# A change to a kernel

A Trainium2 kernel in Tile. Each change is traced through the code before it is run; then its result is given, and at the end why.

## The inputs

From the reference program:

~~~python
kernel_name = 'mk_macaron_d2_jaxref_r8_d865b0'
~~~

The reference program's inputs, by name, type and shape:

~~~text
L0_attn_x: float32 [8, 256, 128]
L0_attn_Wq: float32 [128, 128]
L0_attn_Wk: float32 [128, 128]
L0_attn_Wv: float32 [128, 128]
L0_attn_Wo: float32 [128, 128]
L0_attn_Wbeta: float32 [16, 128]
L0_attn_rms_weight: float32 [128]
L0_ffn_gate_w: float32 [8, 128]
L0_ffn_gate_b: float32 [8]
L0_ffn_w1: float32 [8, 128, 512]
L0_ffn_b1: float32 [8, 512]
L0_ffn_w2: float32 [8, 512, 128]
L0_ffn_b2: float32 [8, 128]
L1_attn_w_qkv: float32 [128, 384]
L1_attn_w_out: float32 [128, 128]
L1_attn_b_out: float32 [128]
L1_attn_gamma: float32 [128]
L1_attn_beta: float32 [128]
L1_ffn_Wg: float32 [128, 8]
L1_ffn_W1: float32 [8, 128, 256]
L1_ffn_W2: float32 [8, 256, 128]
~~~

## The kernel

This version passes the check below. Parts that the changes do not touch are left out, as marked.

~~~python
from contextlib import ExitStack
import concourse.bass as bass
import concourse.tile as tile
from concourse.ap import dram_disjoint_views
from concourse import mybir
from concourse.masks import make_identity
from concourse._compat import with_exitstack
F32 = mybir.dt.float32
I32 = mybir.dt.int32
AF = mybir.ActivationFunctionType
ALU = mybir.AluOpType
AX = mybir.AxisListType
PSUM = bass.MemoryType.PSUM
DRAM = bass.MemoryType.DRAM
P = 128
B, S, D = 8, 256, 128
NH, HD = 16, 8
E = 8
SL = P // B
NT = S // SL
TB = 4
NB = NT // TB
BW = TB * P
CT = TB * SL
F0, F1 = 512, 256
CHUNKS = [(0, 4), (4, 4), (8, 4), (12, 2), (14, 2)]
CAP = B * S // E
EPS = 1e-5
QSCALE = 1.0 / HD**0.5
class Weave:
    def __init__(self):
        self.free = dict.fromkeys(("pe", "act", "dve", "pool", "sp"), 0.0)
        self.done = {}
        self.now = 0.0
        self.streams, self.at, self.nexts = [], [], []
    def also(self, engine, us, lag=0.2):
        self.free[engine] = max(self.now, self.free[engine]) + us
        return self.free[engine] + lag
    def mark(self, key, us=None):
        self.done[key] = self.now if us is None else us
    def spawn(self, stream):
        self.streams.append(stream)
        self.at.append(self.now)
        self.nexts.append(next(stream, None))
    def run(self, streams):
        for s in streams:
            self.spawn(s)
        streams, at, nexts = self.streams, self.at, self.nexts
        while any(n is not None for n in nexts):
            best = None
            for i, n in enumerate(nexts):
# ... lines 52 to 59 left out
                else:
                    continue
                if best is None or (start, at[i]) < best[:2]:
                    best = start, at[i], i
            start, _, i = best
            if nexts[i][0] in self.free:
                engine, us, lag = (*nexts[i], 0.2)[:3]
                self.free[engine] = start + us
                start += us + lag
# ... lines 69 to 71 left out
def kernel_body(ctx: ExitStack, tc: tile.TileContext, a: dict, out: bass.AP):
    nc = tc.nc
    act, dve, pe, pool = nc.scalar, nc.vector, nc.tensor, nc.gpsimd
    const = ctx.enter_context(tc.tile_pool(name="const", bufs=1))
    work = ctx.enter_context(tc.tile_pool(name="work", bufs=2))
    small = ctx.enter_context(tc.tile_pool(name="small", bufs=3))
    psum = {}
    x = const.tile([P, NT, D], F32, name="x")
    first = CHUNKS[0][1]
    nc.sync.dma_start(out=x[:, :first, :], in_=a["x"][:, :first, :])
    def load(name, cols, queue=nc.sync):
        t = const.tile([P, cols], F32, name=f"w_{name}")
        queue.dma_start(out=t, in_=a[name])
        return t
# ... lines 86 to 88 left out
    W1 = const.tile([D, E, F1], F32, name="w_W1")
    W2 = const.tile([P, E, F1 // P, D], F32, name="w_W2")
    ident = const.tile([P, P], F32, name="ident")
    make_identity(nc, ident)
    ones = const.tile([P, P], F32, name="ones")
    pool.memset(ones, 1.0)
    mean_col = const.tile([P, 1], F32, name="mean_col")
    pool.memset(mean_col, 1.0 / D)
    eps5 = const.tile([P, 1], F32, name="eps5")
    pool.memset(eps5, EPS)
    eps6 = const.tile([P, 1], F32, name="eps6")
    pool.memset(eps6, 1e-6)
    rev = const.tile([P, E], F32, name="rev")
    for e in range(E):
        pool.memset(rev[:, e : e + 1], float(E - e))
    earlier = const.tile([P, P], F32, name="earlier")
# ... lines 105 to 108 left out
    row = const.tile([P, 4], I32, name="row")
    pool.iota(row, pattern=[[0, 4]], base=0, channel_multiplier=1)
    col = const.tile([P, 4], I32, name="col")
    pool.iota(col, pattern=[[1, 4]], base=0, channel_multiplier=0)
    dve.tensor_scalar(row, row, 3, 3, ALU.logical_shift_right, ALU.bitwise_and)
    part = const.tile([P, 4], F32, name="part")
    dve.tensor_tensor(part, row, col, ALU.is_equal)
    dve.tensor_scalar(part, part, QSCALE, None, ALU.mult)
    x1 = const.tile([P, NT, D], F32, name="x1")
    zero = const.tile([P, 4 * D], F32, name="zero")
    pool.memset(zero, 0.0)
    rows0 = load("rows0", 5 * D + NH + 1, act)
    wqT, wkT, wvT, woT, b2 = (rows0[:, i * D : (i + 1) * D] for i in range(5))
    b2 = b2[:E, :]
    wbT, rms_w = rows0[:, 5 * D : 5 * D + NH], rows0[:, 5 * D + NH :]
    rows1 = const.tile([P, 7 * D + E], F32, name="w_rows1")
    wq1, wk1, wv1, w_out, b_out, gamma, beta = (rows1[:, i * D : (i + 1) * D] for i in range(7))
    Wg = rows1[:, 7 * D :]
    def slots_of(n):
        return (2 * n * P + E * (P - 1)) // P
    def bank(tag, bufs, shape, name):
        return psum["pool"].tile(shape, F32, tag=tag, name=name, bufs=bufs)
    def misc(shape, name):
        return bank("misc", psum["misc"], shape, name)
    def bc(t, n):
        return t.unsqueeze(len(t.shape)).to_broadcast([*t.shape, n])
    def bc_mid(t, n):
        return t.unsqueeze(1).to_broadcast([t.shape[0], n, t.shape[1]])
    def stats(src, n, name, space=small, tag=""):
        mv = space.tile([P, n, 2], F32, name=f"mv{name}", tag=f"mv{n}{tag}")
        for i in range(n):
            st = small.tile([P, 6], F32, name=f"st{name}_{i}", tag="st", bufs=4)
            dve.bn_stats(st, src[:, i, :])
            dve.bn_aggr(mv[:, i, :], st)
        rstd = space.tile([P, n], F32, name=f"rstd{name}", tag=f"rstd{n}{tag}")
        act.activation(rstd, mv[:, :, 1], AF.Sqrt, bias=eps5)
        rs = space.tile([P, n], F32, name=f"rs{name}", tag=f"rs{n}{tag}")
        dve.reciprocal(rs, rstd)
        return mv, rs
    def normalized(dst, src, n, name):
        mv, rs = stats(src, n, name)
        off = small.tile([P, n], F32, name=f"off{name}", tag=f"off{n}")
        dve.scalar_tensor_tensor(off, mv[:, :, 0], -1.0, rs, ALU.mult, ALU.mult)
        for i in range(n):
            act.activation(
                dst[:, i, :], src[:, i, :], AF.Identity, bias=off[:, i : i + 1], scale=rs[:, i : i + 1]
            )
    def softmax(lg, n, name, space=small, bufs=None):
        mx = space.tile([P, n], F32, name=f"mx{name}", tag=f"mx{n}", bufs=bufs)
        dve.tensor_reduce(mx, lg, AX.X, ALU.max)
        d = space.tile([P, n, E], F32, name=f"sd{name}", tag=f"sd{n}", bufs=bufs)
        dve.tensor_tensor(d, lg, bc(mx, E), ALU.subtract)
        ex = space.tile([P, n, E], F32, name=f"ex{name}", tag=f"ex{n}", bufs=bufs)
        act.activation(ex, d, AF.Exp)
        sm = space.tile([P, n], F32, name=f"sm{name}", tag=f"sm{n}", bufs=bufs)
        dve.tensor_reduce(sm, ex, AX.X, ALU.add)
        rc = space.tile([P, n], F32, name=f"rc{name}", tag=f"rc{n}", bufs=bufs)
        dve.reciprocal(rc, sm)
        p = space.tile([P, n, E], F32, name=f"p{name}", tag=f"p{n}", bufs=bufs)
        dve.tensor_tensor(p, ex, bc(rc, E), ALU.mult)
        return p
    def first_max(p, n, name, space=small, bufs=None, tag=""):
        mx = space.tile([P, n], F32, name=f"fm{name}", tag=f"fm{n}", bufs=bufs)
        dve.tensor_reduce(mx, p, AX.X, ALU.max)
        eq = space.tile([P, n, E], F32, name=f"fe{name}", tag=f"fe{n}", bufs=bufs)
        dve.tensor_tensor(eq, p, bc(mx, E), ALU.is_equal)
        rk = space.tile([P, n, E], F32, name=f"fr{name}", tag=f"fr{n}", bufs=bufs)
        dve.tensor_tensor(rk, eq, bc_mid(rev, n), ALU.mult)
        m2 = space.tile([P, n], F32, name=f"fn{name}", tag=f"fn{n}", bufs=bufs)
        dve.tensor_reduce(m2, rk, AX.X, ALU.max)
        oh = space.tile([P, n, E], F32, name=f"oh{name}", tag=f"oh{n}{tag}", bufs=bufs)
        dve.tensor_tensor(oh, rk, bc(m2, E), ALU.is_equal)
        half = space.tile([P, n], F32, name=f"fh{name}", tag=f"fh{n}{tag}", bufs=bufs)
        dve.tensor_scalar(half, mx, 0.5, None, ALU.mult)
        return oh, half
    def run(g):
        for _ in g:
            pass
    def layer0():
        engines = {getattr(mybir.EngineType, e) for e in ("PE", "Activation", "DVE", "Pool", "SP")}
        with tc.tile_pool(name="scan", bufs=2) as scan, tc.tile_pool(
            name="dram", bufs=2, space=DRAM
        ) as dram, tc.tile_pool(name="moe", bufs=2) as moe, tc.manual_schedule(engines=engines):
            layer0_parts(scan, dram, moe)
    def layer0_parts(scan, dram, moe):
        weave = Weave()
        also, mark = weave.also, weave.mark
        sync = nc.sync
        xd = dram.tile([B, S, D], F32, name="xd", tag="xd", bufs=1)
        n_f = F0 // P
        n_c = len(CHUNKS)
        tile_no = const.tile([P, slots_of(NT)], F32, name="tile_no")
# ... lines 201 to 205 left out
        calls = {("in", c): CHUNKS[c] for c in (0, 1)}
        t0 = CHUNKS[2][0]
        calls["in", 2] = t0, NT - t0
        for c in range(n_c):
            calls["out", c] = CHUNKS[c]
        is_sorted = {("in", 2)} | {("out", c) for c in range(3)}
        chosen = {}
        def layer_norm(dst, t0, n, name, tag):
            mv = small.tile([P, n, 2], F32, name=f"mv{name}", tag=f"mv{n}{tag}", bufs=1)
            yield "dve", 0.45 * n
            for i in range(n):
                st = small.tile([P, 6], F32, name=f"st{name}_{i}", tag="st", bufs=4)
                dve.bn_stats(st, x[:, t0 + i, :])
                dve.bn_aggr(mv[:, i, :], st)
            yield "act", 0.3
            rstd = small.tile([P, n], F32, name=f"rstd{name}", tag=f"rstd{n}{tag}", bufs=1)
            act.activation(rstd, mv[:, :, 1], AF.Sqrt, bias=eps5)
            yield "dve", 0.3
            rs = small.tile([P, n], F32, name=f"rs{name}", tag=f"rs{n}{tag}", bufs=1)
            dve.reciprocal(rs, rstd)
            off = small.tile([P, n], F32, name=f"off{name}", tag=f"off{n}{tag}", bufs=1)
            dve.scalar_tensor_tensor(off, mv[:, :, 0], -1.0, rs, ALU.mult, ALU.mult)
            yield "act", 0.3 * n
            for i in range(n):
                act.activation(
                    dst[:, i, :], x[:, t0 + i, :], AF.Identity, bias=off[:, i : i + 1],
                    scale=rs[:, i : i + 1],
                )
        def gates(key):
            t0, n = calls[key]
            name = "g" + "".join(map(str, key))
            def own(shape, tag, dt=F32):
                return moe.tile(shape, dt, name=f"{tag}{name}", tag=f"{tag}{n}", bufs=1)
            def kept(shape, tag):
                return moe.tile(shape, F32, name=f"{tag}{name}", tag=f"{tag}{n}k", bufs=2)
            xn = moe.tile([P, n, D], F32, name=f"xn{name}", tag=f"xn{n}", bufs=1)
            lg = own([P, n, E], "lg")
            yield from layer_norm(xn, t0, n, name, "g")
            xTs = []
            for g in range(0, n, TB):
# ... lines 246 to 251 left out
                xT = work.tile([P, m * P], F32, name=f"xT{name}_{g}", tag=f"xT{m}{key in is_sorted}")
# ... lines 253 to 278 left out
            dve.tensor_tensor(p, ex, bc(rc, E), ALU.mult)
            def best(p, k):
                mx = own([P, n], f"fm{k}")
                dve.tensor_reduce(mx, p, AX.X, ALU.max)
# ... lines 283 to 308 left out
            for g in range(0, n, TB):
# ... lines 310 to 315 left out
                gT = work.tile([E, BW], F32, name=f"gT{name}_{g}", tag="gT", bufs=1)
# ... lines 317 to 325 left out
        def route(key):
# ... lines 327 to 332 left out
            def own(shape, tag, dt=F32, bufs=1):
                return moe.tile(shape, dt, name=f"{tag}{name}", tag=f"{tag}{n}", bufs=bufs)
# ... lines 335 to 347 left out
            pe.matmul(pc[:, 0, :], lhsT=earlier, rhs=src[:, n - 1, :], start=True, stop=True)
            pe.matmul(pc[:, 1, :], lhsT=ones, rhs=src[:, n - 1, :], start=True, stop=True)
            yield "dve", 1.2
            ti = own([P, E], "ti", I32)
            dve.tensor_scalar(ti, pc[:, 1, :], float(P - 1), None, ALU.add)
            tj = own([P, E], "tj", I32)
            dve.tensor_scalar(tj, ti, 7, None, ALU.logical_shift_right)
            ends = [own([P, E], f"end{i}") for i in range(3)]
            prev = tj
            for i, s in enumerate((1, 2, 4)):
                dve.tensor_tensor(ends[i][:, s:], prev[:, s:], prev[:, : E - s], ALU.add)
                dve.tensor_copy(ends[i][:, :s], prev[:, :s])
                prev = ends[i]
            end = ends[2]
            base = own([P, E], "base")
            dve.tensor_tensor(base, end, tj, ALU.subtract)
            base2 = own([P, E], "base2")
            dve.scalar_tensor_tensor(base2, base, float(P), pc[:, 0, :], ALU.mult, ALU.add)
            yield "dve", 5 * t
            at = own([P, n, E], "at")
            dve.scalar_tensor_tensor(at, src, -1.0, bc_mid(base2, n), ALU.add, ALU.add)
            slots = []
            for i in range(2):
                sel = own([P, n, E], "sel")
                dve.tensor_tensor(sel, at, c["o"][i], ALU.mult)
                slot = moe.tile([P, n], I32, name=f"slot{name}_{i}", tag=f"slot{i}_{n}", bufs=2)
                with nc.allow_low_precision("whole numbers below 4096"):
                    dve.tensor_reduce(slot, sel, AX.X, ALU.add)
                slots.append(slot)
            yield "dve", 0.9
# ... lines 378 to 380 left out
            )
            te = own([P, nt], "te")
            dve.tensor_reduce(te, past, AX.X, ALU.add)
            tei = moe.tile([P, nt], I32, name=f"tei{name}", tag=f"tei{n}", bufs=2)
            dve.tensor_scalar(tei, te, float(E - 1), None, ALU.min)
            c.update(slots=slots, te=tei)
            mark(("expert", key))
            views = dram_disjoint_views(dram_of[key][0], 2 * n)
# ... lines 389 to 397 left out
        def dram_rows(i, nt):
            wide = -(-nt // 4) * 4
            rows = [
                nc.dram_tensor(f"rows_{i}_{k}", [m * P, D], F32, kind="Internal").ap()
                for k, m in enumerate((wide, nt))
            ]
            act.dma_start(
                out=rows[0].rearrange("(p r w) d -> p r (w d)", p=P, w=4),
                in_=zero.unsqueeze(1).to_broadcast([P, wide // 4, 4 * D]),
            )
            return rows
        WB = 5
        uses = []
        loaded = []
        released = [0]
        def ahead():
            while len(loaded) < min(len(uses), released[0] + WB):
# ... lines 415 to 417 left out
                w = moe.tile([P, F0 + F0 + n_f], F32, name=f"w{len(loaded)}", tag="w", bufs=WB)
# ... lines 419 to 429 left out
        def first(w, f):
            return w[:, f * P : (f + 1) * P]
        def second(w, f):
            return w[:, F0 + f * D : F0 + (f + 1) * D]
        def bias(w, f):
            return w[:, 2 * F0 + f : 2 * F0 + f + 1]
        taken = [0]
        results = [0]
        def take():
            taken[0] += 1
            return loaded[taken[0] - 1]
        banks = [0]
        def h_bank(name, shape):
            k = banks[0]
            if k >= 3:
                yield "emptied", k - 3
            banks[0] += 1
            return k, lambda: bank("h", 3, shape, name)
        def emptying(k, us, f):
            yield "act", us
            f()
            mark(("emptied", k))
        products = {}
        def dense(key):
# ... lines 454 to 458 left out
            for e in range(E + 1):
# ... lines 460 to 467 left out
                for f in range(n_f):
# ... lines 469 to 474 left out
                    if e < E:
                        ph = new()
                        pe.matmul(ph[:, : n * P], lhsT=first(w, f), rhs=xT, start=True, stop=True)
                        h = work.tile([P, BW], F32, name=f"h{name}_{e}_{f}", tag="h", bufs=2 * n_f)
                        def relu(h=h, ph=ph, w=w, f=f):
                            act.activation(h[:, : n * P], ph[:, : n * P], AF.Relu, bias=bias(w, f))
# ... lines 481 to 508 left out
        def experts(key):
# ... lines 510 to 515 left out
            def fetch(g):
                if g < len(groups):
                    t, m = groups[g]
                    xs = moe.tile([P, TB, D], F32, name=f"xs{name}_{t}", tag="xs", bufs=2)
                    sync.dma_start(
                        out=xs[:, :m], in_=rows[t * P : (t + m) * P].rearrange("(q p) d -> p q d", p=P)
                    )
                    sources[g] = xs, m
                    return also("sp", 0.4, 2.5)
            def turn(g):
                if g < len(groups):
                    k, new = yield from h_bank(f"pt{name}_{g}", [P, TB, P])
                    yield "pe", 0.6, 0.05
                    xs, m = sources.pop(g)
                    pt = new()
                    for i in range(m):
                        pe.transpose(pt[:, i, :], xs[:, i, :], ident)
                    xT = moe.tile([P, TB, P], F32, name=f"xT{name}_{g}", tag="xsT", bufs=2)
                    weave.spawn(emptying(k, 0.6, lambda: act.copy(xT[:, :m], pt[:, :m])))
                    turned[g] = xT, k
            def store(k, y, py, t, m):
                yield "act", 0.6
                act.copy(y[:, :m], py[:, :m])
                mark(("evicted", k))
                yield "sp", 0.4, 2.5
                t0 = t - m + 1
                sync.dma_start(
                    out=ys[t0 * P : (t + 1) * P].rearrange("(q p) d -> p q d", p=P), in_=y[:, :m]
                )
                if t == nt - 1:
                    mark(("computed", key))
            def second_of(t, w, h, py, k):
# ... lines 548 to 554 left out
                if t % TB == TB - 1 or t == nt - 1:
                    m = t % TB + 1
                    y = moe.tile([P, TB, D], F32, name=f"y{name}_{t}", tag="y")
# ... lines 558 to 564 left out
            for t in range(nt):
# ... lines 566 to 580 left out
                h = work.tile([P, n_f, P], F32, name=f"h{name}_{t}", tag="h", bufs=2 * n_f)
                for f in range(n_f):
                    pe.matmul(ph[:, f, :], lhsT=first(w, f), rhs=xT[:, t % TB, :], start=True, stop=True)
                def relu(h=h, ph=ph, w=w):
                    for f in range(n_f):
                        act.activation(h[:, f, :], ph[:, f, :], AF.Relu, bias=bias(w, f))
# ... lines 587 to 593 left out
        def combining(key, parts):
# ... lines 595 to 599 left out
            for j in range(2 * n + 3):
                if j < 2 * n:
                    yield "pool", 1.3, 0
                    y = moe.tile([P, D], F32, name=f"yg{name}_{j}", tag="yg", bufs=6)
# ... lines 604 to 623 left out
        states, prepared = {}, {}
        MB = 6
        def preparing():
            for c in range(n_c):
                yield "x", ("in", c)
                yield from prepare(c)
        def prepare(c):
# ... lines 631 to 633 left out
            xn = work.tile([P, TB, D], F32, name=f"xn{name}", tag="xn0", bufs=1)
# ... lines 635 to 640 left out
            xT = scan.tile([P, BW], F32, name=f"xT{name}", tag="xTs", bufs=1)
            act.copy(xT[:, :w], pt[:, :n].rearrange("p a b -> p (a b)"))
            def by_batch(t):
                return t.rearrange("p b (c s) -> p c b s", s=SL)
            stored = []
            for i, (wT, m, f) in enumerate(
                ((wkT, P, AF.Silu), (wvT, P, AF.Silu), (wqT, P, AF.Silu), (wbT, NH, AF.Sigmoid))
            ):
                yield "pe", 0.22 * n
                pp = bank("mp", 1, [m, BW], f"pp{name}_{i}")
                pe.matmul(pp[:, :w], lhsT=wT, rhs=xT[:, :w], start=True, stop=True)
                yield "act", 0.2 + 0.15 * n
                tag = f"sp{i % 2 if i < 3 else 3}"
                sp = scan.tile([m, BW], F32, name=f"sp{name}_{i}", tag=tag, bufs=1)
                sp = sp[:, :w].rearrange("m (b t) -> m b t", b=B)
                act.activation(by_batch(sp), pp[:, :w].rearrange("p (c b s) -> p c b s", b=B, s=SL), f)
                dt = dram.tile([B, m, ct], F32, name=f"dt{name}_{i}", tag=f"dt{i}_{ct}")
                sync.dma_start(out=dt.rearrange("b m t -> m b t"), in_=sp)
                stored.append((dt, also("sp", 0.4, 2.8)))
            got = []
            if c:
                yield "states", CHUNKS[c - 1][0]
            for i, (dt, when) in enumerate(stored):
                yield "until", when
                yield "sp", 0.4, 0
                if i < 3:
                    t = scan.tile([P, HD, CT], F32, name=f"t{name}_{i}", tag=f"t{i}", bufs=1)
                    sync.dma_start(
                        out=t[:, :, :ct], in_=dt.rearrange("b (n h) t -> (b n) h t", h=HD)
                    )
                    t = t[:, :, :ct]
                else:
                    t = scan.tile([P, CT], F32, name=f"bt{name}", tag="bt")[:, :ct]
                    sync.dma_start(out=t, in_=dt.rearrange("b n t -> (b n) t"))
                got.append((t, weave.now + 2.8))
            (k, at_k), (v, at_v), (q, at_q), (bt, at_b) = got
            inv = []
            for i, (t, when) in enumerate(((k, at_k), (q, at_q))):
                yield "until", when
                yield "act", 0.2 + 0.14 * n
                sq = scan.tile([P, CT, HD], F32, name=f"sq{name}_{i}", tag="sq", bufs=1)[:, :ct]
                act.activation(sq.rearrange("p t h -> p h t"), t, AF.Square)
                yield "dve", 0.25 + 0.14 * n
                ss = small.tile([P, CT], F32, name=f"ss{name}_{i}", tag="ss")[:, :ct]
                dve.tensor_reduce(ss, sq, AX.X, ALU.add)
                sm = small.tile([P, CT], F32, name=f"sm{name}_{i}", tag="ssm")[:, :ct]
                dve.tensor_scalar(sm, ss, 1e-30, None, ALU.max)
                yield "act", 0.3
                nr = small.tile([P, CT], F32, name=f"nr{name}_{i}", tag="nr")[:, :ct]
                act.activation(nr, sm, AF.Sqrt)
                yield "dve", 0.3
                ne = small.tile([P, CT], F32, name=f"ne{name}_{i}", tag="ne")[:, :ct]
                dve.tensor_scalar(ne, nr, 1e-6, None, ALU.add)
                ri = small.tile([P, CT], F32, name=f"ri{name}_{i}", tag="ri")[:, :ct]
                dve.reciprocal(ri, ne)
                inv.append(ri)
            yield "until", at_b
# ... lines 698 to 700 left out
            kn = scan.tile([P, CT, HD + 1], F32, name=f"kn{name}", tag="kn")[:, :ct]
            dve.memset(kn[:, :, HD : HD + 1], -1.0)
            dve.tensor_tensor(kn[:, :, :HD], k.rearrange("p h t -> p t h"), bc(inv[0], HD), ALU.mult)
            yield "dve", 0.1 + 0.14 * n
            kb = scan.tile([P, CT, HD], F32, name=f"kb{name}", tag="kb")[:, :ct]
            dve.scalar_tensor_tensor(kb, kn[:, :, :HD], -1.0, bc(bt, HD), ALU.mult, ALU.mult)
            yield "dve", 0.1 + 0.2 * n
            qn = scan.tile([P, CT, HD], F32, name=f"qn{name}", tag="qn")[:, :ct]
            dve.tensor_tensor(qn, q.rearrange("p h t -> p t h"), bc(inv[1], HD), ALU.mult)
            prepared[c] = (qn, kn, kb, v)
            for i in range(n):
# ... lines 712 to 714 left out
                M = scan.tile([P, SL, HD, HD + 1], F32, name=f"M{name}_{i}", tag="M", bufs=MB)
                vs = v.rearrange("p h t -> p t h")[:, i * SL + 1 : min((i + 1) * SL + 1, ct)]
                act.copy(M[:, : vs.shape[1], :, HD], vs)
                states[t0 + i] = M
                mark(("room", t0 + i))
        def scanning():
            last = None
            for c in range(n_c):
                yield "room", CHUNKS[c][0]
                last = yield from steps(c, last)
        def steps(c, last):
            t0, n = CHUNKS[c]
            ct = n * SL
            _, kn, kb, v = prepared[c]
            end = small.tile([P, HD, HD], F32, name=f"end{c}", tag="end", bufs=2)
            def M(t):
                return states[t0 + t // SL][:, t % SL] if t < ct else end
            yield "dve", 1.2
            if c == 0:
                dve.memset(M(0)[:, :, :HD], 0.0)
            else:
                dve.tensor_copy(M(0)[:, :, :HD], last)
            def e_of(t, mk):
                e = small.tile([P, HD], F32, name=f"e{c}_{t}", tag="e")
                dve.tensor_reduce(e, mk, AX.X, ALU.add)
                return e
            def mk_of(t, name):
                mk = small.tile([P, HD, HD + 1], F32, name=f"mk{c}_{name}", tag="mk")
                dve.tensor_tensor(mk, M(t), bc_mid(kn[:, t + 1], HD), ALU.mult)
                return mk
            m0 = small.tile([P, HD, HD], F32, name=f"m0{c}", tag="u")
            dve.tensor_tensor(m0, M(0)[:, :, :HD], bc_mid(kn[:, 0, :HD], HD), ALU.mult)
            mk = mk_of(0, 0)
            m0k = e_of("m", m0)
            r = small.tile([P, HD], F32, name=f"r{c}_0", tag="r")
            dve.tensor_tensor(r, m0k, v[:, :, 0], ALU.subtract)
            for t in range(ct):
                if t and t % SL == SL - 1 and t + 1 < ct:
                    yield "room", t0 + t // SL + 1
                yield "dve", 0.74, 0.05
                more = t + 1 < ct
                if more:
                    rk = small.tile([P, HD], F32, name=f"rk{c}_{t}", tag="rk")
                    dot = small.tile([P, 1], F32, name=f"dot{c}_{t}", tag="dot")
                    dve.tensor_tensor_reduce(
                        rk, r, kn[:, t + 1, :HD], 1.0, 0.0, ALU.mult, ALU.add, dot
                    )
                u = small.tile([P, HD, HD], F32, name=f"u{c}_{t}", tag="u")
                dve.tensor_tensor(u, bc(kb[:, t], HD), bc_mid(r, HD), ALU.mult)
                if more:
                    e = e_of(t, mk)
                dve.tensor_tensor(M(t + 1)[:, :, :HD], M(t)[:, :, :HD], u, ALU.add)
                if more:
                    r = small.tile([P, HD], F32, name=f"r{c}_{t + 1}", tag="r")
                    dve.scalar_tensor_tensor(r, kb[:, t], dot, e, ALU.mult, ALU.add)
                if t + 2 < ct:
                    mk = mk_of(t + 1, t + 1)
                if t % SL == SL - 1:
                    mark(("states", t0 + t // SL))
            return end
        def finishing():
            for c in range(n_c):
                yield from finish(c)
        def finish(c):
# ... lines 779 to 781 left out
            o = scan.tile([P, BW], F32, name=f"o{name}", tag="o", bufs=1)
            o = o[:, : n * P].rearrange("p (d t) -> p d t", d=HD)
            for i in range(n):
                yield "states", t0 + i
                yield "dve", 1.15
                qn = prepared[c][0]
                M = states.pop(t0 + i)
                ts = slice(i * SL, (i + 1) * SL)
                qm = scan.tile([P, SL, HD, HD], F32, name=f"qm{name}_{i}", tag="qm")
# ... lines 791 to 798 left out
            prepared.pop(c)
            yield "sp", 0.4, 2.8
            do = dram.tile([P, HD, ct], F32, name=f"do{name}", tag=f"do{ct}")
            sync.dma_start(out=do, in_=o)
            yield "sp", 0.4, 2.8
            ot = scan.tile([P, BW], F32, name=f"ot{name}", tag="ot", bufs=1)
# ... lines 805 to 807 left out
            oT = scan.tile([P, TB, B, SL], F32, name=f"oT{name}", tag="oT", bufs=1)
            act.copy(oT[:, :n], ot.rearrange("p b (c s) -> p c b s", s=SL))
            yield "act", 0.2 + 0.13 * n
            o2 = scan.tile([P, TB, B, SL], F32, name=f"o2{name}", tag="o2", bufs=1)
# ... lines 812 to 820 left out
            rm = small.tile([P, TB], F32, name=f"rm{name}", tag="rm")[:, :n]
# ... lines 822 to 830 left out
            ri = small.tile([P, TB], F32, name=f"ri{name}", tag="rmi")[:, :n]
# ... lines 832 to 839 left out
        def routing():
            for key in calls:
                if key[0] == "out":
                    yield "finished", key[1]
                    if key[1] > 1:
                        yield "x", ("out", key[1] - 2)
                yield from gates(key)
        def tensor():
            for key in calls:
                yield from experts(key) if key in is_sorted else dense(key)
        def adds():
            for key in calls:
                if key not in is_sorted:
                    yield from adding(key)
        def combines():
            for key in calls:
                if key == ("in", 2):
                    yield from combining(
                        key, [(("in", c), sum(CHUNKS[c]) - 1) for c in range(2, n_c)]
                    )
                elif key in is_sorted:
                    yield from combining(key, [(key, sum(CHUNKS[key[1]]) - 1)])
        def moving():
# ... lines 863 to 868 left out
            for c, (t0, n) in enumerate(CHUNKS):
# ... lines 870 to 876 left out
                half, rest = divmod(t0 + n, NT // 2)
                if rest == 0:
                    yield "sp", 0.4, 2.5
                    half -= 1
                    sync.dma_start(
                        out=x1.rearrange("p (b q) d -> p q b d", q=2)[:, half],
                        in_=xd[:, half * P : (half + 1) * P, :].rearrange("b s d -> s b d"),
                    )
        for key, (_, n) in calls.items():
# ... lines 886 to 889 left out
    def choose(p, name, own, made):
        def total(t, n, tag):
            s = own.tile([P, n], F32, name=f"cs{name}{tag}", tag=f"cs{n}", bufs=2)
            dve.tensor_reduce(s, t.rearrange("p c k -> p k c"), AX.X, ALU.add)
            yield
            pc = misc([P, n], f"pc{name}{tag}")
            pe.matmul(pc, lhsT=ones, rhs=s, start=True, stop=True)
            return pc
        thr = own.tile([P, E], F32, name=f"thr{name}", tag="thr", bufs=2)
        dve.memset(thr, 0.0)
        bits = own.tile([P, 3, E], I32, name=f"bits{name}", tag="bits", bufs=2)
        for k in range(3):
            dve.memset(bits[:, k, :], (k + 1) << 28)
        for rnd in range(15):
            cand = own.tile([P, 3, E], F32, name=f"cand{name}_{rnd}", tag="cand", bufs=2)
            dve.tensor_tensor(cand.bitcast(I32), bits, bc_mid(thr.bitcast(I32), 3), ALU.bitwise_or)
            ge = own.tile([P, NT, 3 * E], F32, name=f"ge{name}_{rnd}", tag="ge", bufs=2)
# ... lines 907 to 912 left out
            ok = own.tile([P, 4, E], F32, name=f"ok{name}_{rnd}", tag="ok", bufs=2)
            dve.tensor_copy(ok[:, 3, :], thr)
            if rnd < 14:
                less = own.tile([P, 3, E], I32, name=f"bits{name}_{rnd}", tag="bits", bufs=2)
# ... lines 917 to 921 left out
            thr = own.tile([P, E], F32, name=f"thr{name}_{rnd}", tag="thr", bufs=2)
            dve.tensor_reduce(thr, ok.rearrange("p k e -> p e k"), AX.X, ALU.max)
        gt = own.tile([P, NT, E], F32, name=f"gt{name}", tag="gt")
        dve.tensor_tensor(gt, p, bc_mid(thr, NT), ALU.is_gt)
        pc = yield from total(gt, E, "gt")
        room = own.tile([P, E], F32, name=f"room{name}", tag="room")
        dve.tensor_scalar(room, pc, -1.0, float(CAP), ALU.mult, ALU.add)
        eq = own.tile([P, NT, E], F32, name=f"eq{name}", tag="eq")
        dve.tensor_tensor(eq, p, bc_mid(thr, NT), ALU.is_equal)
        cum = own.tile([P, NT, E], F32, name=f"cum{name}", tag="cum")
# ... lines 932 to 938 left out
        lt = own.tile([P, NT, E], F32, name=f"lt{name}", tag="lt")
        dve.tensor_tensor(lt, pk, bc_mid(room, NT), ALU.is_lt)
        chosen = own.tile([P, NT, E], F32, name=f"ch{name}", tag="ch")
        dve.tensor_tensor(chosen, lt, eq, ALU.mult)
        dve.tensor_tensor(chosen, chosen, gt, ALU.add)
        took = own.tile([P, NT], F32, name=f"took{name}", tag="took")
        dve.tensor_reduce(took, chosen, AX.X, ALU.max)
        free = own.tile([P, NT], F32, name=f"free{name}", tag="free")
        dve.tensor_scalar(free, took, -1.0, 1.0, ALU.mult, ALU.add)
        may = own.tile([P, NT, E], F32, name=f"may{name}", tag="may")
        dve.tensor_tensor(may, chosen, bc(free, E), ALU.max)
        pm = own.tile([P, NT, E], F32, name=f"pm{name}", tag="pm")
        dve.tensor_tensor(pm, may, p, ALU.mult)
        sc = own.tile([P, NT, E], F32, name=f"sc{name}", tag="sc")
        dve.scalar_tensor_tensor(sc, may, 1.0, pm, ALU.subtract, ALU.add)
        oh, _ = first_max(sc, NT, name, own)
        gate = own.tile([P, NT, E], F32, name=f"cg{name}", tag="cg")
        dve.scalar_tensor_tensor(gate, oh, 0.5, p, ALU.mult, ALU.mult)
        made[name] = gate
    def ffn1(which, store):
        name = f"g{which}"
        n_f = F1 // P
        with tc.tile_pool(name=f"ffn1{which}", bufs=1) as own:
            xT = own.tile([P, NT * P], F32, name=f"xT{name}")
            lg = own.tile([P, NT, E], F32, name=f"lg{name}")
# ... lines 964 to 968 left out
            def head(blk):
                mv, rs = mvs[blk]
                xn = own.tile([P, TB, D], F32, name=f"xn{name}_{blk}", tag="xn", bufs=2)
# ... lines 972 to 998 left out
            def second(blk, e, hs):
# ... lines 1000 to 1009 left out
                y = own.tile([P, TB, D], F32, name=f"y{name}_{blk}_{e}", tag="y", bufs=28)
# ... lines 1011 to 1017 left out
            for n, (blk, e) in enumerate(order):
                hs = []
                for f in range(n_f):
# ... lines 1021 to 1025 left out
                    h = own.tile([P, BW], F32, name=f"h{name}_{blk}_{e}_{f}", tag=f"h{f}", bufs=2)
# ... lines 1027 to 1044 left out
    def layer1_attention():
        H1 = HD + 1
        with tc.tile_pool(name="att1", bufs=1) as own, tc.tile_pool(name="att2", bufs=2) as two:
            vs = [own.tile([P, 4, NH * H1 + 32 - H1], F32, name=f"va{i}") for i in range(2)]
# ... lines 1049 to 1053 left out
            later = []
            def s_bank(shape, name):
                return bank("s", 6, shape, name)
            def project(bp):
                xn = two.tile([P, 4, D], F32, name=f"xna{bp}", tag="xna")
                normalized(xn, x1[:, 4 * bp : 4 * bp + 4, :], 4, f"a{bp}")
                yield
                pt = s_bank([P, 4, P], f"pta{bp}")
                for i in range(4):
                    pe.transpose(pt[:, i, :], xn[:, i, :], ident)
                xT = two.tile([P, 2 * S], F32, name=f"xTa{bp}", tag="xTa")
                act.copy(xT, pt.rearrange("p a b -> p (a b)"))
                xb = two.tile([P, 4, D], F32, name=f"xba{bp}", tag="xba")
                pool.tensor_tensor(xb, xn, bc_mid(b_out, 4), ALU.add)
                yield
                pq = s_bank([P, 2 * S], f"pq{bp}")
                pe.matmul(pq, lhsT=wq1, rhs=xT, start=True, stop=True)
                pk = s_bank([P, 2 * S], f"pk{bp}")
                pe.matmul(pk, lhsT=wk1, rhs=xT, start=True, stop=True)
                q = two.tile([P, 2 * S], F32, name=f"q{bp}", tag="q")
                act.copy(q, pq)
                k = two.tile([P, 4, 2 * S], F32, name=f"k{bp}", tag="k")
                for j in range(4):
                    if j % 2:
                        act.activation(k[:, j, :], pk, AF.Copy, scale=part[:, j : j + 1])
                    else:
                        dve.tensor_scalar(k[:, j, :], pk, part[:, j : j + 1], None, ALU.mult)
                yield
                pv = s_bank([P, 4, D], f"pv{bp}")
                for i in range(4):
                    pe.matmul(pv[:, i, :], lhsT=xT[:, i * P : (i + 1) * P], rhs=wv1, start=True, stop=True)
                v = vs[bp % 2]
                dve.tensor_copy(
                    v[:, :, : NH * H1].rearrange("p i (h d) -> p i h d", d=H1)[:, :, :, :HD],
                    pv.rearrange("p i (h d) -> p i h d", d=HD),
                )
                made[bp] = q, k, v, xb
                yield
            def scores(b, j):
# ... lines 1093 to 1104 left out
                for g in range(4):
                    w = two.tile([P, 2, S], F32, name=f"w{b}_{j}_{g}", tag="w", bufs=10)
# ... lines 1107 to 1112 left out
            def weighted(b, j, ws, state):
# ... lines 1114 to 1126 left out
                if j == 0:
                    state[b] = two.tile([P, 4, S], F32, name=f"sums{b}", tag="sums")
# ... lines 1129 to 1132 left out
            def finish(b, sums):
                xb = made[b // 2][3][:, 2 * (b % 2) : 2 * (b % 2) + 2, :]
                on = two.tile([P, 2, NH, HD], F32, name=f"on{b}", tag="on")
                for qc in range(2):
# ... lines 1137 to 1141 left out
                    den = small.tile([P, 4, 4], F32, name=f"den{b}_{qc}", tag="den")
                    dve.tensor_scalar(den, pq[:, :, :, HD], 1e-6, None, ALU.add)
                    rd = small.tile([P, 4, 4], F32, name=f"rd{b}_{qc}", tag="rd")
# ... lines 1145 to 1152 left out
                oT = two.tile([P, 2, P], F32, name=f"oTa{b}", tag="oTa")
# ... lines 1154 to 1158 left out
                y = two.tile([P, 2, D], F32, name=f"ya{b}", tag="ya")
                dve.tensor_tensor(y, pw, xb, ALU.add)
                yield
                z = two.tile([P, 2, D], F32, name=f"za{b}", tag="za")
# ... lines 1163 to 1168 left out
            def piece():
                while later:
                    if next(later[0], "end") != "end":
                        return
                    later.pop(0)
# ... lines 1174 to 1176 left out
            def drain(held):
                weighted(*held, state)
                if held[1] == 3:
                    later.append(finish(held[0], state[held[0]]))
# ... lines 1181 to 1196 left out
    def with_psum(name, n_misc, f, *args):
        psum["misc"] = n_misc
        with tc.tile_pool(name=name, bufs=2, space=PSUM) as psum["pool"]:
            f(*args)
# ... lines 1201 to 1216 left out
    def wide(v):
        return np.broadcast_to(v, (P, v.shape[-1]))
# ... lines 1219 to 1239 left out
def kernel(**inputs):
# ... lines 1241 to 1244 left out
    for name, v in _layout(inputs).items():
        arrays[f"in_{name}_dram"] = v
        args[name] = nc.dram_tensor(
            f"in_{name}_dram", v.shape, mybir.dt.from_np(v.dtype), kind="ExternalInput"
        ).ap()
    out = nc.dram_tensor("out_0_dram", (B, S, D), F32, kind="ExternalOutput").ap()
# ... lines 1251 to 1255 left out
~~~

## The check

Each version is built for the chip and then run in the instruction-level simulator with its race detector on. The run must end, and the outputs must be finite and agree with the reference within bounds. A version can fail by a data race, a semaphore race, a deadlock, NaN or inf, wrong values, a read of memory that it has not written, or a refusal by the build. The simulator fills memory that was never written with NaN and refuses most reads of bytes that still belong to an earlier tile. Tile gives a tile its slot at its first write; tiles of one tag take their slots in the order in which the code first writes them, while other ready work may be reordered; a deadlock over slots is found when the kernel is built. The race detector takes semaphore waits and drains, with what follows from them, as order. Queue order serves between TensorE's matmuls and transposes, except in the row-tile case below; on another engine it does not order a compute instruction's write after an earlier compute instruction's read, whatever the distance. It also counts as data races, when nothing orders them, two engines on one PSUM bank and 32-partition quadrant, reads included; two matmuls from different row tiles of one tiling mode into one bank and quadrant; and two Pool instructions in which different Q7 cores both read or both write the same 16 partitions, the cores being counted from each operand's start partition. A wait on an engine's compute instruction covers its earlier compute instructions. Most reads of SBUF or PSUM bytes last written under another tensor's name are refused, padding included.

## Change 1, to the kernel above

~~~diff
--- before.py
+++ after.py
@@ -23,7 +23,7 @@
 BW = TB * P
 CT = TB * SL
 F0, F1 = 512, 256
-CHUNKS = [(0, 4), (4, 4), (8, 4), (12, 2), (14, 2)]
+CHUNKS = [(0, 3), (3, 4), (7, 4), (11, 3), (14, 2)]
 CAP = B * S // E
 EPS = 1e-5
 QSCALE = 1.0 / HD**0.5
@@ -61,6 +61,8 @@
                     continue
                 if best is None or (start, at[i]) < best[:2]:
                     best = start, at[i], i
+            if best is None:
+                raise RuntimeError([(st.__name__, n) for st, n in zip(streams, nexts) if n])
             start, _, i = best
             if nexts[i][0] in self.free:
                 engine, us, lag = (*nexts[i], 0.2)[:3]
@@ -208,7 +210,7 @@
         calls["in", 2] = t0, NT - t0
         for c in range(n_c):
             calls["out", c] = CHUNKS[c]
-        is_sorted = {("in", 2)} | {("out", c) for c in range(3)}
+        is_sorted = set(calls) - {("in", 0), ("out", n_c - 2), ("out", n_c - 1)}
         chosen = {}
         def layer_norm(dst, t0, n, name, tag):
             mv = small.tile([P, n, 2], F32, name=f"mv{name}", tag=f"mv{n}{tag}", bufs=1)
@@ -231,14 +233,24 @@
                     dst[:, i, :], x[:, t0 + i, :], AF.Identity, bias=off[:, i : i + 1],
                     scale=rs[:, i : i + 1],
                 )
+        most = max(n for _, n in calls.values())
+        def flat(shape, n, name, tag, dt, bufs):
+            size = 1
+            for m in shape[1:]:
+                size *= m
+            top = TB if n <= TB else most
+            nt = slots_of(n)
+            room = size // nt * slots_of(top) if size % nt == 0 else size // n * top
+            t = moe.tile([P, room], dt, name=name, tag=f"{tag}{top}", bufs=bufs if top == TB else 1)[:, :size]
+            return t if len(shape) == 2 else t.rearrange("p (a b) -> p a b", b=shape[2])
         def gates(key):
             t0, n = calls[key]
             name = "g" + "".join(map(str, key))
             def own(shape, tag, dt=F32):
-                return moe.tile(shape, dt, name=f"{tag}{name}", tag=f"{tag}{n}", bufs=1)
+                return flat(shape, n, f"{tag}{name}", tag, dt, 1)
             def kept(shape, tag):
-                return moe.tile(shape, F32, name=f"{tag}{name}", tag=f"{tag}{n}k", bufs=2)
-            xn = moe.tile([P, n, D], F32, name=f"xn{name}", tag=f"xn{n}", bufs=1)
+                return flat(shape, n, f"{tag}{name}", f"{tag}k", F32, 2)
+            xn = own([P, n, D], "xn")
             lg = own([P, n, E], "lg")
             yield from layer_norm(xn, t0, n, name, "g")
             xTs = []
@@ -330,8 +342,10 @@
             nt = slots_of(n)
             both = c["both"]
             t = 0.1 + 0.0085 * n
-            def own(shape, tag, dt=F32, bufs=1):
-                return moe.tile(shape, dt, name=f"{tag}{name}", tag=f"{tag}{n}", bufs=bufs)
+            def own(shape, tag, dt=F32, m=n):
+                return flat(shape, m, f"{tag}{name}", tag, dt, 1)
+            def kept(shape, tag, dt=I32):
+                return flat(shape, n, f"{tag}{name}", f"{tag}k", dt, 2)
             yield "dve", 6 * t
             src = both
             s = 1
@@ -348,20 +362,20 @@
             pe.matmul(pc[:, 0, :], lhsT=earlier, rhs=src[:, n - 1, :], start=True, stop=True)
             pe.matmul(pc[:, 1, :], lhsT=ones, rhs=src[:, n - 1, :], start=True, stop=True)
             yield "dve", 1.2
-            ti = own([P, E], "ti", I32)
+            ti = own([P, E], "ti", I32, 1)
             dve.tensor_scalar(ti, pc[:, 1, :], float(P - 1), None, ALU.add)
-            tj = own([P, E], "tj", I32)
+            tj = own([P, E], "tj", I32, 1)
             dve.tensor_scalar(tj, ti, 7, None, ALU.logical_shift_right)
-            ends = [own([P, E], f"end{i}") for i in range(3)]
+            ends = [own([P, E], f"end{i}", F32, 1) for i in range(3)]
             prev = tj
             for i, s in enumerate((1, 2, 4)):
                 dve.tensor_tensor(ends[i][:, s:], prev[:, s:], prev[:, : E - s], ALU.add)
                 dve.tensor_copy(ends[i][:, :s], prev[:, :s])
                 prev = ends[i]
             end = ends[2]
-            base = own([P, E], "base")
+            base = own([P, E], "base", F32, 1)
             dve.tensor_tensor(base, end, tj, ALU.subtract)
-            base2 = own([P, E], "base2")
+            base2 = own([P, E], "base2", F32, 1)
             dve.scalar_tensor_tensor(base2, base, float(P), pc[:, 0, :], ALU.mult, ALU.add)
             yield "dve", 5 * t
             at = own([P, n, E], "at")
@@ -370,7 +384,7 @@
             for i in range(2):
                 sel = own([P, n, E], "sel")
                 dve.tensor_tensor(sel, at, c["o"][i], ALU.mult)
-                slot = moe.tile([P, n], I32, name=f"slot{name}_{i}", tag=f"slot{i}_{n}", bufs=2)
+                slot = kept([P, n], f"slot{i}")
                 with nc.allow_low_precision("whole numbers below 4096"):
                     dve.tensor_reduce(slot, sel, AX.X, ALU.add)
                 slots.append(slot)
@@ -381,7 +395,7 @@
             )
             te = own([P, nt], "te")
             dve.tensor_reduce(te, past, AX.X, ALU.add)
-            tei = moe.tile([P, nt], I32, name=f"tei{name}", tag=f"tei{n}", bufs=2)
+            tei = kept([P, nt], "tei")
             dve.tensor_scalar(tei, te, float(E - 1), None, ALU.min)
             c.update(slots=slots, te=tei)
             mark(("expert", key))
@@ -440,9 +454,11 @@
             return loaded[taken[0] - 1]
         banks = [0]
         def h_bank(name, shape):
-            k = banks[0]
-            if k >= 3:
-                yield "emptied", k - 3
+            k = -1
+            while k != banks[0]:
+                k = banks[0]
+                if k >= 3:
+                    yield "emptied", k - 3
             banks[0] += 1
             return k, lambda: bank("h", 3, shape, name)
         def emptying(k, us, f):
@@ -642,41 +658,34 @@
             act.copy(xT[:, :w], pt[:, :n].rearrange("p a b -> p (a b)"))
             def by_batch(t):
                 return t.rearrange("p b (c s) -> p c b s", s=SL)
-            stored = []
-            for i, (wT, m, f) in enumerate(
-                ((wkT, P, AF.Silu), (wvT, P, AF.Silu), (wqT, P, AF.Silu), (wbT, NH, AF.Sigmoid))
-            ):
-                yield "pe", 0.22 * n
-                pp = bank("mp", 1, [m, BW], f"pp{name}_{i}")
-                pe.matmul(pp[:, :w], lhsT=wT, rhs=xT[:, :w], start=True, stop=True)
+            def relayout(i, pp, m, f, free, t):
+                if i == 2:
+                    yield "stored", c, 0
                 yield "act", 0.2 + 0.15 * n
-                tag = f"sp{i % 2 if i < 3 else 3}"
-                sp = scan.tile([m, BW], F32, name=f"sp{name}_{i}", tag=tag, bufs=1)
+                sp = scan.tile([m, BW], F32, name=f"sp{name}_{i}", tag=f"sp{i % 2 if i < 3 else i}", bufs=1)
                 sp = sp[:, :w].rearrange("m (b t) -> m b t", b=B)
                 act.activation(by_batch(sp), pp[:, :w].rearrange("p (c b s) -> p c b s", b=B, s=SL), f)
+                mark(free)
+                yield "sp", 0.4, 2.8
                 dt = dram.tile([B, m, ct], F32, name=f"dt{name}_{i}", tag=f"dt{i}_{ct}")
                 sync.dma_start(out=dt.rearrange("b m t -> m b t"), in_=sp)
-                stored.append((dt, also("sp", 0.4, 2.8)))
-            got = []
-            if c:
-                yield "states", CHUNKS[c - 1][0]
-            for i, (dt, when) in enumerate(stored):
-                yield "until", when
-                yield "sp", 0.4, 0
+                mark(("stored", c, i))
+                if c:
+                    yield "states", CHUNKS[c - 1][0]
+                yield "sp", 0.4, 2.8
                 if i < 3:
-                    t = scan.tile([P, HD, CT], F32, name=f"t{name}_{i}", tag=f"t{i}", bufs=1)
-                    sync.dma_start(
-                        out=t[:, :, :ct], in_=dt.rearrange("b (n h) t -> (b n) h t", h=HD)
-                    )
-                    t = t[:, :, :ct]
+                    sync.dma_start(out=t, in_=dt.rearrange("b (n h) t -> (b n) h t", h=HD))
                 else:
-                    t = scan.tile([P, CT], F32, name=f"bt{name}", tag="bt")[:, :ct]
                     sync.dma_start(out=t, in_=dt.rearrange("b n t -> (b n) t"))
-                got.append((t, weave.now + 2.8))
-            (k, at_k), (v, at_v), (q, at_q), (bt, at_b) = got
-            inv = []
-            for i, (t, when) in enumerate(((k, at_k), (q, at_q))):
-                yield "until", when
+                mark(("loaded", c, i))
+            def project(i, wT, m, f, t):
+                k, new = yield from h_bank(f"pp{name}_{i}", [m, BW])
+                yield "pe", 0.22 * n, 0.05
+                pp = new()
+                pe.matmul(pp[:, :w], lhsT=wT, rhs=xT[:, :w], start=True, stop=True)
+                weave.spawn(relayout(i, pp, m, f, ("emptied", k), t))
+            def inverse(i, t):
+                yield "loaded", c, i
                 yield "act", 0.2 + 0.14 * n
                 sq = scan.tile([P, CT, HD], F32, name=f"sq{name}_{i}", tag="sq", bufs=1)[:, :ct]
                 act.activation(sq.rearrange("p t h -> p h t"), t, AF.Square)
@@ -693,21 +702,28 @@
                 dve.tensor_scalar(ne, nr, 1e-6, None, ALU.add)
                 ri = small.tile([P, CT], F32, name=f"ri{name}_{i}", tag="ri")[:, :ct]
                 dve.reciprocal(ri, ne)
-                inv.append(ri)
-            yield "until", at_b
+                return ri
+            if c:
+                yield "states", CHUNKS[c - 1][0]
+            k, v, q = (scan.tile([P, HD, CT], F32, name=f"t{name}_{i}", tag=f"t{i}", bufs=1)[:, :, :ct] for i in range(3))
+            bt = scan.tile([P, CT], F32, name=f"bt{name}", tag="bt")[:, :ct]
+            yield from project(0, wkT, P, AF.Silu, k)
+            yield from project(1, wvT, P, AF.Silu, v)
+            yield from project(2, wqT, P, AF.Silu, q)
+            yield from project(3, wbT, NH, AF.Sigmoid, bt)
+            inv = yield from inverse(0, k)
+            yield "loaded", c, 3
             yield "dve", 0.1 + 0.2 * n
             if c > 1:
                 yield "summed", CHUNKS[c - 1][0] - 1
             kn = scan.tile([P, CT, HD + 1], F32, name=f"kn{name}", tag="kn")[:, :ct]
             dve.memset(kn[:, :, HD : HD + 1], -1.0)
-            dve.tensor_tensor(kn[:, :, :HD], k.rearrange("p h t -> p t h"), bc(inv[0], HD), ALU.mult)
+            dve.tensor_tensor(kn[:, :, :HD], k.rearrange("p h t -> p t h"), bc(inv, HD), ALU.mult)
             yield "dve", 0.1 + 0.14 * n
             kb = scan.tile([P, CT, HD], F32, name=f"kb{name}", tag="kb")[:, :ct]
             dve.scalar_tensor_tensor(kb, kn[:, :, :HD], -1.0, bc(bt, HD), ALU.mult, ALU.mult)
-            yield "dve", 0.1 + 0.2 * n
-            qn = scan.tile([P, CT, HD], F32, name=f"qn{name}", tag="qn")[:, :ct]
-            dve.tensor_tensor(qn, q.rearrange("p h t -> p t h"), bc(inv[1], HD), ALU.mult)
-            prepared[c] = (qn, kn, kb, v)
+            prepared[c] = kn, kb, v
+            yield "loaded", c, 1
             for i in range(n):
                 if t0 + i >= MB:
                     yield "summed", t0 + i - MB
@@ -717,6 +733,16 @@
                 act.copy(M[:, : vs.shape[1], :, HD], vs)
                 states[t0 + i] = M
                 mark(("room", t0 + i))
+                if i == 0:
+                    weave.spawn(queries(c, q, inverse))
+        def queries(c, q, inverse):
+            n = CHUNKS[c][1]
+            inv = yield from inverse(2, q)
+            yield "dve", 0.1 + 0.2 * n
+            qn = scan.tile([P, CT, HD], F32, name=f"qns{c}", tag="qn")[:, : n * SL]
+            dve.tensor_tensor(qn, q.rearrange("p h t -> p t h"), bc(inv, HD), ALU.mult)
+            prepared[c, "q"] = qn
+            mark(("queries", c))
         def scanning():
             last = None
             for c in range(n_c):
@@ -725,7 +751,7 @@
         def steps(c, last):
             t0, n = CHUNKS[c]
             ct = n * SL
-            _, kn, kb, v = prepared[c]
+            kn, kb, v = prepared.pop(c)
             end = small.tile([P, HD, HD], F32, name=f"end{c}", tag="end", bufs=2)
             def M(t):
                 return states[t0 + t // SL][:, t % SL] if t < ct else end
@@ -781,10 +807,11 @@
             name = f"o{c}"
             o = scan.tile([P, BW], F32, name=f"o{name}", tag="o", bufs=1)
             o = o[:, : n * P].rearrange("p (d t) -> p d t", d=HD)
+            yield "queries", c
             for i in range(n):
                 yield "states", t0 + i
                 yield "dve", 1.15
-                qn = prepared[c][0]
+                qn = prepared[c, "q"]
                 M = states.pop(t0 + i)
                 ts = slice(i * SL, (i + 1) * SL)
                 qm = scan.tile([P, SL, HD, HD], F32, name=f"qm{name}_{i}", tag="qm")
@@ -796,7 +823,7 @@
                     pe.matmul(pm, lhsT=ident, rhs=qm[:, :, h, :], start=h == 0, stop=h == HD - 1)
                 yield "act", 0.35
                 act.copy(o[:, :, ts].rearrange("p d t -> p t d"), pm)
-            prepared.pop(c)
+            prepared.pop((c, "q"))
             yield "sp", 0.4, 2.8
             do = dram.tile([P, HD, ct], F32, name=f"do{name}", tag=f"do{ct}")
             sync.dma_start(out=do, in_=o)
~~~

### Trace

1. The hunks, in order.
 - CHUNKS becomes (0,3),(3,4),(7,4),(11,3),(14,2): sizes 3,4,4,3,2, which sum to 16.
 - `Weave.run` raises `RuntimeError` when no stream can start.
 - `is_sorted` becomes all calls less ("in",0), ("out",3), ("out",4). That makes ("in",1), ("in",2), ("out",0), ("out",1), ("out",2) sorted.
 - `flat` in pool `moe` gives tags `…4` and `…{most}` and takes slices of a flat tile; `gates` and `route` use it.
 - `h_bank` re-checks its counter after a yield.
 - `prepare` is split into spawned `relayout` streams and `project`; the projections move from PSUM tag "mp" to tag "h".
 - `queries` is a new spawned stream; `prepared` has new keys.
 - `steps` pops `prepared[c]`; `finish` waits on "queries".

2. Sizes of the calls. `calls["in",2]` takes t0 = CHUNKS[2][0] = 7 and n = 9. ("in",0) is (0,3) and ("in",1) is (3,4). So `most` = 9. `slots_of(4)` = (1024+1016)//128 = 15; `slots_of(9)` = (2304+1016)//128 = 25; `slots_of(3)` = 1784//128 = 13; `slots_of(2)` = 1528//128 = 11; `slots_of(1)` = 1272//128 = 9.

3. `flat` arithmetic, as a question: does `size % nt == 0` ever misjudge a tile? For n=4, [P,4,8]: size 32, nt 15, 32%15=2, so room = 32//4*4 = 32. For [P,4,128]: 512%15=2, room 512. For n=3, [P,3,8]: 24%13=11, room 8*4=32. [P,3,128]: 384%13=7, room 512. [P,3]: room 4. For n=2, [P,2,8]: 16%11=5, room 32; [P,2,128]: 256%11=3, room 512. For n=9, [P,9,8]: 72%25=22, room 72; [P,9,128]: 1152%25=2, room 1152. [P,nt]: room slots_of(top), 15 or 25. An `nt*E` tile: n=4, 120%15=0, room 8*15=120; n=3, 104%13=0, room 120. For m=1, [P,E]: 8%9=8, so room = 8*4 = 32, sliced to 8. No tile is smaller than its size, and tiles of one tag agree.

4. `m=n` with [P,E] and m=1 has tag `ti4` for every key, including n=9. `ti`, `tj`, `end0..2`, `base`, `base2` are shared across keys with one buffer. Routes of different keys come from `routing`, which runs `gates(key)` in sequence; where `route` is started is unseen. If a tile of key A is still in use when key B writes first, Tile makes B wait for the release; each is short-lived and its readers precede in route order. `dt` differs (`ti` I32, `base` F32), but each tag keeps one dtype. `at` and `sel` keep n.

5. `flat` with shape length 2 returns a 2-D slice, and with length 3 a rearranged view. A shape of length 4 would break, since only `shape[2]` is used. Printed uses of `own` and `kept` in `gates`/`route` are [P,n,E], [P,n,D], [P,n], [P,nt], [P,E]; left-out ones include probably `past`, whose shape is not printed. `past` is reduced over X into [P,nt], so it has three dimensions. `xn` as [P,n,D] is legal.

6. Bufs. `kept` with top=TB has 2 buffers, with top=9 one buffer. The only n=9 key is ("in",2), so one buffer serves one user per tag, except repeated names. `slots` for i=0,1 have distinct tags `slot0k`, `slot1k`. A tag clash between `gates` and `route` is possible only where names coincide: gates' `kept` makes "…k" tags and route's are `slot0k4`, `tei`+`k4`; gates' own names (`fm{k}`, `lg`, `xn`) do not match these in print.
 Lifetimes of `kept` with 2 buffers: previously ("in",0),("in",1),("out",0..2) with n=4 shared tag `…4k` with 2 slots, and n=2 had its own. Now n=3,4,4,3,2 keys all share two slots: in0, in1, out0, out1, out2, out3, out4. Formerly in0, in1, out0, out1, out2 shared n=4, and out3, out4 shared n=2. Key order of `calls`: in0,in1,in2,out0,...,out4. The third user (out0) must wait until in0 or in1 releases a slot, as in the earlier code; out2, out3 and out4 likewise wait for a slot that an earlier key has released.

7. Is out3's wait a cycle? `gates(("out",3))` in `routing` first yields "finished", 3 and then "x", ("out", 1). The x mark of ("out",1) presumably follows its combining or adding, which is after out1's last use of kept tiles in the emission order. Likewise out4 follows ("out",2). For out2 it follows "x", ("out",0). For out0 and out1 no x wait is printed; `finished` 0 requires x of in0, since prepare(0) waits "x",("in",0). For out1: `finished`,1 requires prepare(1), which waits "x",("in",1), so in1 is combined first. So every slot reuse comes after the last reader in emission order, and under manual schedule no cycle arises. in2 against out0: different tags.

8. The one-buffer `own` tiles shared by in0 (3) and in1 (4), and later keys: written in stream order by `routing`. `xn` tag `xn4`, bufs 1: read by transposes in the same `gates`. Gates run serially inside `routing`. `layer_norm` uses tag `mv{n}g`, `rstd{n}g`, from `small`, so adding n=3 and n=9 tags is small growth.

9. Is route spawned concurrently with the next gates? Its tiles `at4`, `sel4`, `te4` and the scan ones could be shared between two live routes. If routes of in1 and out0 interleaved, a tile of the first would be read after the second's first write in emission order, and Tile would see a wait against a later instruction: a deadlock. in1 and in2 have different n classes for most tiles but share `ti4` … `base24`. In `route`, `base2` is written before `yield "dve", 5*t`, and read by `at` after it; likewise `ti` to `base2` are written within a single resumption after `yield "dve", 1.2`. Only `base2` crosses a yield.

10. Could in2's route write `base2` between in1's write and read? Where `route` is started is left out. If one per-key spawn comes after gates(in1), then in2's route follows gates(in2), a long layer norm of 9 tiles, eighteen-plus yields on dve and act. in2's x needs a DMA only. The time between `base2` and `at` is one dve yield of 5t ≈ 0.67 us. in2 must pass gates (dve 0.45*9 = 4 us and more) and then `yield "dve", 6t` before it writes `base2`. in1's route starts before those dve turns are all done, and picks are by earliest start and waiting time, so the overlap is improbable.

11. `h_bank`: k = -1, banks[0]=0: k=0, no yield, loop ends. At k≥3 it yields "emptied", k-3, and if another stream took the bank meanwhile, it re-yields. Then `banks[0] += 1` with no yield between check and increment. However `new()` runs after the following `yield "pe"`, so two streams may hold k=3 and k=4 and call `new()` in the opposite order. Bank tag order is then 4's tile before 3's. Does Tile deadlock? Bank k=4 waited for emptied 1, k=3 for emptied 0, both already marked, so emission order has evacuations before. The release needed by either first write is already emitted. No cycle.

12. PSUM banks: tag "mp" with `bank("mp", 1, …)` may remain used by transposes `pt` in `prepare` (left out). Fewer users of "mp", same shape [.,512] F32 = one bank for "h". No new tag.

13. `relayout` marks `free` = ("emptied", k) after the act reads pp. sp tags: sp0 (i=0,2), sp1 (i=1), sp3 (i=3). i=2 yields ("stored", c, 0). In the engine-key scheme a yield of a 3-tuple is not an engine, so the lookup of the key is in lines 52–59, left out. `mark(("stored", c, i))` gives a 3-tuple key matching the yielded tuple; existing waits such as ("emptied", k) and ("x", ("in", c)) are matched as whole tuples. sp0's next write follows the store's emission, so the tile wait is backward.

14. `k, v, q` tiles come from a generator expression with `c`, `name` from closure; tags t0,t1,t2, bufs=1, allocated after yield "states". Slot is given at first write, the load in `relayout`. Closure check: `t` in `relayout` is a [:, :, :ct] slice, DMA source "b (n h) t -> (b n) h t" of shape [128,8,ct]. Same shape. `project` for bt: m = NH.
 The t1 (v) tile lives until steps(c) ends its reads? v[:, :, 0] is read at the start of steps(c), and M copies read v in prepare. The load for c+1 yields "states", CHUNKS[c][0], marked by the last step of the chunk's first SL group, after r's initial use. But act.copy of v into M for i up to n-1 waits "summed" etc.; `prepare(c+1)` is in sequence after prepare(c) in `preparing`, so those are emitted earlier. q (t2) for c is read by `queries(c)`, a spawned stream not in that sequence: Square and qn. relayout(c+1, 2) loads q's next tile after "states" of the chunk's first tile and several stages. If queries(c) lagged, its read of q(c) would come after the first write of q(c+1), which can be a deadlock. queries(c) is spawned upon M i=0, before scanning chunk c's first 16 steps (12 us), and needs only act, dve slots; so it normally ends first.

15. Tag `qn`, bufs 2 by the scan pool: qn(c) is read by finish(c); qn(c+2) is written by queries(c+2). Its wait: previously `yield "summed"` of CHUNKS[c-1][0]-1 ahead guaranteed finish(c-2) done. queries(c+2) is spawned after prepare(c+2)'s same wait, "summed", CHUNKS[c+1][0]-1, so finish(c) has summed. kn and kb: kn(c) is read in steps(c) up to its end; kn(c+2) comes after states of CHUNKS[c+1][0], following steps(c). `sq`, `ss`, `nr` tags: `sq` has bufs=1, shared by `inverse(0,k)` of chunk c+1 and `inverse(2,q)` of chunk c. `sq` is written by act, then a `yield "dve"`, then read. Interleaving inverse(2) of c and inverse(0) of c+1 needs queries(c) still alive when prepare(c+1) reaches inverse: same 12 us gap as step 14. For c=0, `prepare(1)` waits "x",("in",1) and states 0.

16. `steps` pops `prepared[c]`: "room" of CHUNKS[c][0] is marked after `prepared[c]` is set. `finish` uses `prepared[c,"q"]` after "queries". Key (c,"q") is separate. `sp` AP in `dt` tags `dt{i}_{ct}`: ct now 48, 64, 64, 48, 32; 3 dram sizes, bufs 2.

17. moving(): `half, rest = divmod(t0 + n, NT // 2)`, NT//2 = 8. Ends t0+n are 3, 7, 11, 14, 16. With the old chunks they were 4, 8, 12, 14, 16, and rest == 0 at 8 (half 0) and 16 (half 1). Now 8 is never an end: 3→(0,3), 7→(0,7), 11→(1,3), 14→(1,6), 16→(2,0). Only half = 2-1 = 1 is loaded. The load for half 0 covers `x1…[:, 0]` from `xd[:, 0:128, :]`. No other printed line writes x1's half 0; `moving` lines 863–868 and 870–876 are left out, but the half branch is unchanged by the diff and was the loader of both halves.

18. Consequence: x1 viewed as "p (b q) d -> p q b d" holds tile b*2+q; with q=0 unwritten, tiles 0,2,4,… hold no data. `project` in layer 1 reads `x1[:, 4*bp : 4*bp+4, :]` through `normalized`, i.e. bn_stats of tile 0 of x1. Those bytes were never written. x1 is a `const` tile, written only in part, so Tile does not refuse the build for lack of any writer; the read returns unwritten memory, which the simulator fills with NaN. Could it be refused or surface as NaN? The check names a read of memory not written as its own failure, but in this simulator such memory is NaN-filled, and only bytes belonging to an earlier tile are refused. `const` has bufs=1 and x1 its own slot, allocated for the whole kernel, so its bytes are never another tile's. The value read is then NaN, found at the first instruction whose input or output is checked, or in the output.

19. Weighing. The certain fault is step 17: half 0 of `x1` is never loaded, on every schedule, given unchanged branch lines. The possible slot cycles of steps 10 and 14 depend on timing with wide margins. The forecast is that the version builds and runs into layer 1 (or whatever first reads x1's first half), where unwritten bytes give NaN. A refusal as an unwritten read is the near alternative.

Verdict before the run: it produces NaN or inf (chance of passing: 4 in 100).

### Result

The version read memory that it had not written, or went out of bounds.

~~~text
RuntimeError: Attempt to read data for sbuf tensor x1_103 (id: 20) accessed memory that's uninitialized
~~~

## Trying a fix

Step 17 found this fault: the unwritten bytes of `x1_103` (id 20) in the message fit half 0 of `x1`, which the `rest == 0` test skips since the new `CHUNKS` never end at 8. The load must follow the chunk that crosses 8.

~~~diff
--- before.py
+++ after.py
@@ -902,6 +902,6 @@
                         in_=x[b * SL : (b + 1) * SL, t0 : t0 + n, :],
                     )
-                half, rest = divmod(t0 + n, NT // 2)
-                if rest == 0:
+                half = (t0 + n) // (NT // 2)
+                if half > t0 // (NT // 2):
                     yield "sp", 0.4, 2.5
                     half -= 1
~~~

The chunk (7, 4) gives 11 // 8 = 1 above 7 // 8 = 0 and loads half 0; (14, 2) gives 2 above 1 and loads half 1; the other three load nothing. Tile orders each load after the stores into `xd` that it reads. No tile or space is added. What remains is a value or race fault hidden behind the stopped run; the layer 0 build already passed its slot check. Chance of passing: 85 in 100.

The patched version passed the check.

The pass confirms that the load of half 0 was the missing write. It cures the fault, adds no order beyond what that load needs, and gives up no part of the change; the patched version was not run on a chip. That Tile orders each load after the stores into `xd` rests on left-out lines. The new test issues one load a chunk, so a chunk that reached the end of both halves would still lose half 0.

## Why change 1 failed

A copy guarded by a test on a running boundary is issued only if some boundary meets that test. The old chunks ended on 8 and 16, which protected both copies. The rule comes from the code's arithmetic and from the check's refusal of unwritten reads. By the code a chip would be harmed too: half of `x1` would be whatever SBUF held (not run).

The trace in hindsight. The cause was found, but the failure was forecast as NaN and came as a refused read. Step 17 decided it. Step 18 is false where it says "only bytes belonging to an earlier tile are refused": the simulator refused uninitialised bytes. Step 10 is false in "eighteen-plus yields" for a layer norm of 9 tiles: printed `layer_norm` yields four times, whatever n. Step 13 is false in "a yield of a 3-tuple is not an engine" as a general rule: `yield "sp", 0.4, 2.8` in `relayout` is a 3-tuple for an engine, and `run` tests only `nexts[i][0] in self.free`. Step 14 is false in "needs only act, dve slots": `queries` begins with `inverse`, whose first yield is `"loaded", c, i`, so it also waits for the store and the load of `q` on the SP queue. Steps 7, 9, 10 (where `route` is started) and 13 rested partly on left-out lines or a guess. So did "Only `base2` crosses a yield" in step 9: the lines that build `past`, after `yield "dve", 0.9`, are left out and may read `end`. The slot-cycle doubts of steps 10 and 14 concern lines that the patch leaves alone, and the patched version met no such cycle.

To carry over. When a table of chunk boundaries changes, run every test that compares a running boundary with a fixed one, such as `rest == 0`, over the new values, and check that each copy it guards is still issued.
